# A change to a kernel

A Trainium2 kernel in Tile. Each change is traced through the code before it is run; then its result is given, and at the end why.

## The inputs

The reference program's inputs, by name, type and shape:

~~~text
L0_attn_x: float32 [16, 512, 128]
L0_attn_ln_g: float32 [128]
L0_attn_ln_b: float32 [128]
L0_attn_Wq: float32 [128, 128]
L0_attn_bq: float32 [128]
L0_attn_Wk: float32 [128, 128]
L0_attn_bk: float32 [128]
L0_attn_Wv: float32 [128, 128]
L0_attn_bv: float32 [128]
L0_attn_Wp: float32 [128, 128]
L0_attn_Wo: float32 [128, 128]
L0_attn_bo: float32 [128]
L0_attn_u_bias: float32 [16, 8]
L0_attn_v_bias: float32 [16, 8]
L0_ffn_k0: bool [256, 512]
L0_ffn_k1: bool [512, 512]
L0_ffn_k2: bool [512, 128]
L0_ffn_s0: float32 []
L0_ffn_s1: float32 []
L0_ffn_s2: float32 []
~~~

## The kernel

This version passes the check below. Parts that the changes do not touch are left out, as marked.

~~~python
import math
from contextlib import ExitStack, nullcontext
import concourse.bass as bass
import concourse.tile as tile
from concourse import mybir
from concourse.masks import make_identity
from concourse._compat import with_exitstack
F32 = mybir.dt.float32
F32R = mybir.dt.float32r
F16 = mybir.dt.float16
BF16 = mybir.dt.bfloat16
U8 = mybir.dt.uint8
I32 = mybir.dt.int32
AF = mybir.ActivationFunctionType
ALU = mybir.AluOpType
AX = mybir.AxisListType
B, S, D, H, DH = 16, 512, 128, 16, 8
P = 128
NC = S // P
DF = 512
NF = DF // P
VW = DH + 1
EPS = 1e-5
ORDERED = {mybir.EngineType.PE, mybir.EngineType.DVE, mybir.EngineType.Activation}
NU = P // 4
UL = 8
NL = NU // UL
UP = NU // 2
NQ = S // 4
LO_OFF, UP_OFF = S - 4, P - 4
WIN = LO_OFF + P
WIND = UP_OFF + P
PAD = P + 1
STEPS = "N0- A0 B0 G1- H1- X0- F0 Y0- T1- N1- V G0 X1- A1 Y1- H0 T0 B1 F1"
L0, L1 = 96, 96 + DH
_OTHERS = ((slice(0, L0), slice(0, L0)), (slice(L1, P), slice(L0, P - DH)))
EARLY = 9
ORDER = (*_OTHERS, (slice(L0, L1), slice(P - DH, P)))
LN_MAX = 11.5
X_MUL, W0_MUL, W1_MUL = 2.0 ** 11, 2.0 ** -4, 2.0 ** -9
def next_place(places, shape):
    tile, at = places
    n = math.prod(shape)
    places[1] += n
    dims = " ".join(f"d{i}" for i in range(len(shape)))
    sizes = {f"d{i}": m for i, m in enumerate(shape)}
    return tile[:, at : at + n].rearrange(f"p ({dims}) -> p {dims}", **sizes)
def attention_order():
    cycles = UP // 2
    last = H * NU // 2
    for c in range(last + 1 + cycles):
        for step in STEPS.split():
            if step == "V":
                if c > cycles:
                    yield "V", *divmod(c - 1 - cycles, cycles)
                elif c < cycles:
                    yield "W", c
                continue
            late = step.endswith("-")
            if late <= c < last + late:
                yield step[0], 2 * (c - late) + int(step[1])
@with_exitstack
def rel_attention_and_binary_ffn(
    ctx: ExitStack,
    tc: tile.TileContext,
    x,
    ln_g,
# ... lines 68 to 72 left out
    Wv,
    bv,
    Wp,
    Wo,
    bo,
    u_bias,
# ... lines 79 to 87 left out
):
    nc = tc.nc
    scale = DH ** -0.5
    const = ctx.enter_context(tc.tile_pool(name="const", bufs=1))
    dram = ctx.enter_context(tc.tile_pool(name="dram", bufs=1, space=bass.MemoryType.DRAM))
    def cst(name, shape, dt=F32):
        return const.tile(shape, dt, tag=name, name=name)
    def scr(name, shape, dt):
        return dram.tile(shape, dt, tag=name, name=name)
    qu_scr = scr("qu_scr", [4, DH * H, B // 2, 2, S, 2], F16)
    qv_scr = scr("qv_scr", [4, DH * H, 5, NL, NC, UL, B], F16)
    k_scr = scr("k_scr", [4, DH * H, B, S], F16)
    p_scr = scr("p_scr", [4, DH * H, 2, WIN + 4], F16)
    pd_scr = scr("pd_scr", [4, DH * H, 2, 2, WIND + 1], F16)
    v_scr = scr("v_scr", [P, B, H, NC * VW], F32)
    sum_scr = scr("sum_scr", [H, DH, B, 2 * P], F32)
    rden_scr = scr("rden_scr", [H, B, 2 * P], F32)
    early_scr = scr("early_scr", [EARLY * DH, B, 2 * P], F32)
    res_scr = scr("res_scr", [B, S, D], F32)
    Q_PARTS, P_PARTS, K_PARTS = ((0, 3), (1, 2)), ((0, 2), (1, 3)), ((0, 2), (1, 3))
    ident = cst("ident", [P, P])
    ident_b = cst("ident_b", [P, P], BF16)
    sel = cst("sel", [P, P])
    wo_sb = cst("wo_sb", [P, D])
    e_scale = cst("e_scale", [P, 1])
    f_c = cst("f_c", [P, 1])
    k_flat = [cst(f"k_{n}", [P, 4 * S + 2], F16) for n in range(2)]
    k_t = [t[:, : 4 * S].rearrange("p (g j) -> p g j", g=4) for t in k_flat]
    win = [cst(f"win_{n}", [P, 2, WIN], F16) for n in range(2)]
    win_d = [cst(f"win_d_{n}", [P, 2, WIND], F16) for n in range(2)]
    q_t = [cst(f"q_{n}", [P, 16, S], F16) for n in range(2)]
    qc_t = [t[:, :4].rearrange("p g (n i m) -> p g n i m", n=2, m=2) for t in q_t]
    qp_t = [t[:, 4:12].rearrange("p (s r) (a u b) -> p s r a u b", s=2, a=NC, u=UL) for t in q_t]
    qd_t = [t[:, 12:].rearrange("p (t r) (a u b) -> p t r a u b", t=2, a=NC, u=UL) for t in q_t]
    v_t = [cst(f"v_{n}", [P, B * NC * VW], F32) for n in range(2)]
    early = ctx.enter_context(tc.tile_pool(name="early", bufs=1))
    wk = ctx.enter_context(tc.tile_pool(name="wk", bufs=2))
    psa = ctx.enter_context(tc.tile_pool(name="psa", bufs=1, space=bass.MemoryType.PSUM))
    e_t = [None, early.tile([P, B, NC, NC, 64], F32, tag="e_1", name="e_1")]
    a_t = psa.tile([P, 2, 2 * P], F32, tag="a", name="a_t")
    a_flat = a_t.rearrange("p g i -> p (g i)")
    sums = [early.tile([P, B, 2 * P], F32, tag="sums", name="sums")]
    spare = sums[0].rearrange("p b (n i) -> p (b n i)", n=2).rearrange("p (n i) -> p n i", i=S)
    places = [e_t[1].bitcast(F16).rearrange("p b c a i -> p (b c a i)"), 0]
    def load_head(h, m):
        src = p_scr.rearrange("t (d h) s j -> (t d) h s j", h=H)[:, h]
        src_d = pd_scr.rearrange("t (d h) s n j -> (t d) h s n j", h=H)[:, h]
        def load(n):
            rows_n = slice(32 * n, 32 * n + 32)
            nc.sync.dma_start(
                k_t[m][rows_n], k_scr.rearrange("t (d h) b j -> (t d) h b j", h=H)[:, h, n::4, :]
            )
            nc.sync.dma_start(win[m][rows_n], src[:, :, 3 - n : 3 - n + WIN])
            r, side = n // 2, n % 2
            nc.sync.dma_start(win_d[m][rows_n], src_d[:, side, :, 1 - r : 1 - r + WIND])
        return [lambda n=n: load(n) for n in range(4)]
    def load_values(h, m):
        nc.sync.dma_start(v_t[m].rearrange("p (b f) -> p b f", b=B), v_scr[:, :, h])
    def load_queries(h, l):
# ... lines 147 to 149 left out
        def load(n):
            rows_n = slice(32 * n, 32 * n + 32)
            nc.sync.dma_start(
                qc_t[m][rows_n, :, n // 2].rearrange("p g i m -> p g (i m)"),
# ... lines 154 to 162 left out
            )
        return [lambda n=n: load(n) for n in range(4)]
    with ExitStack() as pre:
        setup = pre.enter_context(tc.tile_pool(name="setup", bufs=1))
        work = pre.enter_context(tc.tile_pool(name="work", bufs=2))
        psp = pre.enter_context(tc.tile_pool(name="psp", bufs=1, space=bass.MemoryType.PSUM))
        q_banks = psp.tile([P, 2, S], F32, tag="q", name="q_banks")
        p_banks = [psp.tile([P, S], F32, tag=f"p_{n}", name=f"p_{n}") for n in range(5)]
        F_BANKS = (2, 3, 4)
        turns = {}
        def psw(name, banks=(0, 1)):
            turns[banks] = turns.get(banks, 0) + 1
            return p_banks[banks[turns[banks] % len(banks)]]
        def sts(name, shape, dt=F32):
            return setup.tile(shape, dt, tag=name, name=name)
        def load(name, src, shape, dt=F32):
            t = sts(name, shape, dt)
            nc.sync.dma_start(t, src)
            return t
        def row(src):
            return src.rearrange("(o d) -> o d", o=1)
        xn_all = {}
        XB = 6
        RB = 3
        SPAN = 13.4
        def load_x(b):
            xn_all[b] = work.tile([P, NC, D], F32, tag="xn", name=f"xn_{b}", bufs=XB)
            nc.sync.dma_start(xn_all[b], x[b].rearrange("(c p) d -> p c d", p=P))
# ... lines 191 to 197 left out
        s_cols = sts("s_cols", [P, 3])
        for n, src in enumerate((s0, s1)):
            nc.sync.dma_start(s_cols[:, n : n + 1], src.partition_broadcast(P))
        k1_r = load("k1_r", k1.rearrange("(t p) f -> p t f", p=P), [P, NF, DF], U8)
        load_x(1)
# ... lines 203 to 207 left out
        nc.sync.dma_start(rows[0:1, 0, :], row(bq))
        for n, src in ((1, u_bias), (2, v_bias)):
            nc.sync.dma_start(rows[n : n + 1, 0, :], src.rearrange("h (o d) -> o h d", o=1))
        nc.sync.dma_start(rows[3:4, 1, :], row(bk))
        gb = sts("gb", [2, P])
        for n, src in enumerate((ln_g, ln_b)):
            nc.sync.dma_start(gb[n : n + 1, :], row(src))
        pe_sb = k_t[1][:, 2:].bitcast(F32).rearrange("p g j -> p (g j)")
        nc.sync.dma_start(pe_sb, peT)
        load_x(2)
        wv_sb = load("wv_sb", Wv, [P, D])
        bo_sb = load("bo_sb", bo.partition_broadcast(P), [P, D])
        for b in range(3, XB):
            load_x(b)
        bv_col = sts("bv_col", [P, 1])
        for dst, src in ORDER:
            nc.sync.dma_start(wo_sb[dst], Wo[src])
            nc.sync.dma_start(bv_col[dst], bv[src].rearrange("(d o) -> d o", o=1))
        make_identity(nc, ident)
        nc.gpsimd.tensor_copy(ident_b, ident)
        nc.gpsimd.tensor_copy(
            sel.rearrange("p (r w) -> p r w", w=32),
            ident.rearrange("p (r w) -> p r w", w=32)[:, :, DH : DH + 1].to_broadcast([P, 4, 32]),
        )
        st1 = sts("st1", [P, B, NC, 2])
        once = cst("once", [P, B, NC])
        def norm(b):
            xn = xn_all[b]
            for c in range(NC):
                bn = work.tile([P, 6], F32, tag="bn", name=f"bn_{b}_{c}", bufs=4)
                nc.vector.bn_stats(bn, xn[:, c, :])
                nc.vector.bn_aggr(st1[:, b, c, :], bn)
            var = st1[:, b, :, 1]
            v, r, t = (
                work.tile([P, 2, NC], F32, tag=name, name=f"{name}_{b}")
                for name in ("var", "root", "step")
            )
            nc.vector.tensor_scalar(v[:, 0], var, EPS, None, ALU.add)
            nc.vector.tensor_scalar(v[:, 1], var, 1.0 + EPS, EPS * EPS, ALU.mult, ALU.add)
            nc.scalar.activation(r, v, AF.Sqrt)
            nc.vector.reciprocal(r, r)
            nc.vector.tensor_tensor(t, v, r, ALU.mult)
            nc.vector.tensor_tensor(t, t, r, ALU.mult)
            nc.vector.tensor_scalar(t, t, -0.5, 1.5, ALU.mult, ALU.add)
            nc.vector.tensor_tensor(r, r, t, ALU.mult)
            for c in range(NC):
                nc.vector.tensor_scalar(
                    xn[:, c, :], xn[:, c, :], st1[:, b, c, 0:1], r[:, 1, c : c + 1], ALU.subtract, ALU.mult
                )
            nc.vector.tensor_tensor(t[:, 0], v[:, 1], r[:, 1], ALU.mult)
            nc.vector.tensor_tensor(once[:, b], t[:, 0], r[:, 0], ALU.mult)
        norm(0)
        sgn = sts("sgn", [P, 3])
        tmp3 = sts("tmp3", [P, 3])
        w_mul = sts("w_mul", [P, 3])
        kd = k_t[1][:, :2].bitcast(F32).rearrange("p g j -> p (g j)")
        w0_sb = sts("w0_sb", [P, 1, DF], F16)
        w1_sb = next_place(places, [NF, DF])
# ... lines 266 to 268 left out
        nc.vector.tensor_tensor(sgn[:, :2], sgn[:, :2], tmp3[:, :2], ALU.subtract)
        nc.vector.tensor_scalar(w_mul[:, 0:1], sgn[:, 0:1], 2.0 * W0_MUL, None, ALU.mult)
        nc.vector.tensor_scalar(w_mul[:, 1:2], sgn[:, 1:2], 2.0 * W1_MUL, None, ALU.mult)
        nc.vector.tensor_scalar(w_mul[:, 2:3], sgn[:, 1:2], -W1_MUL, None, ALU.mult)
        nc.vector.tensor_tensor(kd, k0_r[:, 0, :], k0_r[:, 1, :], ALU.subtract)
        nc.vector.tensor_scalar(w0_sb[:, 0, :], kd, w_mul[:, 0:1], None, ALU.mult)
        for t in range(NF):
            nc.scalar.activation(
                w1_sb[:, t, :], k1_r[:, t, :], AF.Identity, bias=w_mul[:, 2:3], scale=w_mul[:, 1:2]
            )
        def last_weights():
            nc.vector.tensor_tensor(tmp3[:, :2], s_cols[:, :2], sgn[:, :2], ALU.mult)
            nc.vector.tensor_tensor(f_c, tmp3[:, 0:1], tmp3[:, 1:2], ALU.mult)
            nc.vector.tensor_tensor(f_c, f_c, s_cols[:, 2:3], ALU.mult)
            nc.vector.tensor_scalar(f_c, f_c, 4.0 / (X_MUL * W0_MUL * W1_MUL), None, ALU.mult)
            nc.scalar.activation(w2_sb, k2_r, AF.Copy, bias=-1.0, scale=2.0)
        wq_d, wk_d, wp_d = (sts(name, [P, D]) for name in ("wq_d", "wk_d", "wp_d"))
# ... lines 286 to 288 left out
        def by_feature(t):
            return t.rearrange("p (h d) -> p d h", d=DH)
        def of_feature(t):
            return t.rearrange("p (d h) -> p d h", h=H)
        def vectors():
            for n in range(2):
                nc.gpsimd.tensor_copy(of_feature(rows_d[:, n]), by_feature(rows[:, n]))
            for dst, src in ((wp_d, wp_sb), (wq_d, wq_sb), (wk_d, wk_sb)):
                before = nc.gpsimd.tensor_copy(of_feature(dst), by_feature(src))
            with tc.issue_after(before.ins):
                clear()
            pt = psw("ptr_rows")
            for n in range(2):
                nc.tensor.transpose(pt[:, 4 * n : 4 * n + 4], rows_d[:, n], ident[:4, :4])
            nc.tensor.transpose(pt[:, 8:10], gb, ident[:2, :2])
            with tc.issue_after(first_split[0].ins):
                nc.vector.tensor_copy(cols, pt[:, :10])
# ... lines 306 to 312 left out
        b_cols = sts("b_cols", [P, 3])
        nc.gpsimd.memset(ab, 1.0)
        def absolute():
            for dst, src in (
                (w_abs[:, 0, :], wq_sb),
                (w_abs[:, 1, :], wk_sb),
                (w_abs[:, 2, :], wp_sb),
                (rows_abs, rows),
                (t_abs[:, 0:2], cols[:, 8:10]),
            ):
                nc.scalar.activation(dst, src, AF.Abs)
            nc.vector.tensor_scalar(t_abs[:, 2:3], t_abs[:, 0:1], LN_MAX, t_abs[:, 1:2], ALU.mult, ALU.add)
            nc.vector.tensor_scalar(ab[:, 0], ab[:, 1], t_abs[:, 2:3], None, ALU.mult)
        def powers():
            pb = psw("bounds")
            w = w_abs.rearrange("p n d -> p (n d)")
            nc.tensor.matmul(pb[:, : 2 * D], lhsT=ab[:, 0], rhs=w[:, : 2 * D], start=True, stop=False)
            nc.tensor.matmul(
                pb[:, : 2 * D],
                lhsT=ab[:4, 1],
                rhs=rows_abs.rearrange("p n d -> p (n d)"),
                start=False,
                stop=True,
            )
            nc.tensor.matmul(
                pb[:, 2 * D : 3 * D], lhsT=ab[:, 1], rhs=w[:, 2 * D :], start=True, stop=True
            )
# ... lines 340 to 356 left out
        def positions():
            pp = psw("pp")
            nc.tensor.matmul(pp, lhsT=wp_d, rhs=pe_sb, start=True, stop=True)
            hi, lo = [t[:, PAD : PAD + S] for t in p_half]
            nc.scalar.copy(hi, pp)
            nc.vector.tensor_tensor(lo, pp, hi, ALU.subtract)
        def windows():
            for n in range(2):
                for part in P_PARTS[n]:
                    for side, x0, d0 in ((0, PAD, PAD + S - P + 2), (1, 0, PAD - P + 1)):
                        nc.sync.dma_start(p_scr[part, :, side], p_half[n][:, x0 : x0 + WIN + 4])
                        for t in range(2):
                            nc.sync.dma_start(
                                pd_scr[part, :, side, t], p_half[n][:, d0 - 2 * t : d0 - 2 * t + WIND + 1]
                            )
        after = [next_place(places, [NL * NC, UL, B]) for _ in range(2)]
# ... lines 373 to 383 left out
        def clear():
            for t in v_b:
                nc.gpsimd.memset(t, 1.0)
            for t in p_half + qu_t:
                nc.gpsimd.memset(t, 0.0)
        def clear_queries(b):
            nc.gpsimd.memset(q_t[b % 2][:, 2 * (b // 2) : 2 * (b // 2) + 2].bitcast(F32), 0.0)
        x2T, flipped = {}, {}
        x2T_places = [spare[:, 2], spare[:, 3], kd, pe_sb]
        def halves_to(src, n, hi, lo):
            nc.scalar.activation(hi, src, AF.Identity, bias=b_cols[:, n : n + 1])
            for r in range(4) if len(src.shape) == 4 else [slice(None)]:
                nc.vector.scalar_tensor_tensor(
                    lo[:, r], src[:, r], b_cols[:, n : n + 1], hi[:, r], ALU.add, ALU.subtract
                )
        def transposed2(b):
            pt = psw(f"pt2_{b}")
            for c in range(NC):
                nc.tensor.transpose(pt[:, c * P : (c + 1) * P], xn_all[b][:, c, :], ident)
            acts[b, 0] = [parts(b, 0)]
            split(pt, *acts[b, 0][0], relu=False)
            flipped[b] = pt
            if b + XB < B:
                load_x(b + XB)
            if b:
                with_bias(b)
        def with_bias(b):
            x2T[b] = x2T_places[b % 4]
            nc.scalar.activation(x2T[b], flipped.pop(b), AF.Identity, bias=b_c, scale=g_c)
# ... lines 413 to 430 left out
        def project_k(b):
            pk = psw(f"pk_{b}")
            nc.tensor.matmul(pk, lhsT=wk_d, rhs=x2T[b], start=True, stop=True)
            hv = [work.tile([P, S], F16, tag=f"hv{m}", name=f"hv{m}_{b}", bufs=3) for m in range(2)]
            halves_to(pk, 2, *hv)
            for m in range(2):
                for part in K_PARTS[m]:
                    nc.sync.dma_start(k_scr[part, :, b, :], hv[m])
# ... lines 439 to 454 left out
        def next_quads():
            for n in range(2):
                first = qv_all[n][:, 0].rearrange("p (x u) b -> p x u b", u=UL)
                end = NL * NC - NC
                nc.scalar.copy(after[n][:, :, : UL - 1], first[:, :, 1:])
                nc.scalar.copy(after[n][:, :end, UL - 1], first[:, NC:, 0])
                nc.scalar.copy(after[n][:, end : end + NC - 1, UL - 1], first[:, 1:NC, 0])
                nc.vector.memset(after[n][:, end + NC - 1, UL - 1], 0.0)
        def quads_stored(l):
            for n in range(2):
                src = qv_all[n].rearrange("p r (l q) b -> p r l (q b)", l=NL)[:, :, l]
                last = after[n].rearrange("p (l a) u b -> p l (a u b)", l=NL)[:, l]
                for part in Q_PARTS[n]:
                    dst = qv_scr[part].rearrange("f r l a u b -> f r l (a u b)")[:, :, l]
                    nc.sync.dma_start(dst[:, :4], src)
                    nc.sync.dma_start(dst[:, 4], last)
        acts, first_split = {}, []
        LAST = B - 1
        last_parts = {n: [[next_place(places, [S]) for _ in range(2)] for _ in range(NF)] for n in (1, 2)}
        last_res = next_place(places, [2 * S]).bitcast(F32)
        def split(src, hi, lo, relu):
            if relu:
                nc.scalar.activation(hi, src, AF.Relu)
                return nc.vector.scalar_tensor_tensor(lo, src, 0.0, hi, ALU.max, ALU.subtract)
            else:
                nc.scalar.activation(hi, src, AF.Copy, scale=X_MUL)
                nc.vector.scalar_tensor_tensor(lo, src, X_MUL, hi, ALU.mult, ALU.subtract)
        def parts(b, layer, f=0):
            if b == LAST and layer > 0:
                return last_parts[layer][f]
            if layer == 0 and b % 6 < 2:
                both = spare[:, b % 6].bitcast(F16).rearrange("p (m i) -> p m i", m=2)
                return [both[:, m] for m in range(2)]
            return [
                work.tile([P, S], F16, tag=f"h{layer}{m}", name=f"h{layer}{m}_{b}_{f}", bufs=(4, 5, 4)[layer])
                for m in "hl"
            ]
# ... lines 492 to 504 left out
        def ffn_split(b, layer, f, ph):
            part = parts(b, layer + 1, f)
            last = split(ph, *part, relu=True)
            if (b, layer, f) == (0, 0, NF - 1):
                first_split.append(last)
            acts.setdefault((b, layer + 1), []).append(part)
        def ffn_layer(b, layer, f):
            ph = psw(f"ph{layer}_{b}_{f}", F_BANKS)
            ffn_products(b, layer, f, ph)
            ffn_split(b, layer, f, ph)
        def ffn_residual(b):
            res = last_res if b == LAST else spare[:, 4 + b % (RB + 1)]
            rows_of = res.rearrange("p (c d) -> p c d", c=NC)
            nc.sync.dma_start(rows_of, x[b].rearrange("(c p) d -> p c d", p=P))
            last = nc.gpsimd.tensor_tensor(
                rows_of, rows_of, bo_sb.unsqueeze(1).to_broadcast([P, NC, D]), ALU.add
            )
            if 2 <= b < 10:
                with tc.issue_after(last.ins):
                    for n in range(2):
                        clear_queries(2 * (b - 2) + n)
            acts[b, 3] = res
# ... lines 527 to 540 left out
        def ffn_out(b):
            res = acts[b, 3]
            by_row = once[:, b]
            nc.vector.tensor_scalar(by_row, by_row, f_c, None, ALU.mult)
            for c in range(NC):
                cs = slice(c * D, (c + 1) * D)
                nc.vector.scalar_tensor_tensor(
                    res[:, cs], a_flat[:, cs], by_row[:, c : c + 1], res[:, cs], ALU.mult, ALU.add
                )
            nc.sync.dma_start(
                res_scr[b].rearrange("(c p) d -> p c d", p=P), res.rearrange("p (c d) -> p c d", c=NC)
            )
        def biases():
            pt = psw("pt_bias")
            nc.tensor.matmul(
                pt[:, :D], lhsT=bv_col.to_broadcast([P, P]), rhs=wo_sb, start=True, stop=True
            )
            nc.vector.tensor_tensor(bo_sb, pt[:, :D], bo_sb, ALU.add)
        def split_beside(f):
            part, whole = parts(LAST, 2, f), spare[:, f % 2]
            nc.scalar.activation(whole, a_flat, AF.Relu)
            nc.gpsimd.tensor_copy(part[0], whole)
            nc.gpsimd.tensor_tensor(part[1], whole, part[0], ALU.subtract)
            acts[LAST, 2].append(part)
# ... lines 565 to 599 left out
        def more():
            nonlocal turn
            turn += rate
            if not queue:
                for do in stores.pop(0) if stores else ():
                    do()
            while turn >= 1 and queue:
                queue.pop(0)()
                turn -= 1
# ... lines 609 to 614 left out
        for b in range(LAST):
# ... lines 616 to 620 left out
            more()
            for n in ((0, 1), (2, 3))[b] if b < 2 else (b + 2,):
                if n < B:
                    ffn_residual(n)
# ... lines 625 to 628 left out
    big = big_end.enter_context(tc.tile_pool(name="big", bufs=1))
    with ExitStack() as att:
        ps = att.enter_context(tc.tile_pool(name="ps", bufs=1, space=bass.MemoryType.PSUM))
        s_t = [
            [ps.tile([P, 2, NC, 4, B], F32, tag=f"s_{n}_{m}", name=f"s_{n}_{m}") for m in range(2)]
            for n in range(3)
        ]
        t_t = ps.tile([P, 4, 2, P], BF16, tag="t", name="t_t")
        t_bank = t_t.rearrange("p n f i -> p (n f i)").bitcast(F32).rearrange("p (g i) -> p g i", g=2)
        manual = ExitStack()
        manual.enter_context(tc.manual_schedule(engines=ORDERED))
        def scores(n, half, st):
            side_m, u = st["m"], st["u"]
            sp = st["ps"][half]
            blocks = sp.rearrange("p c a r b -> p (c a) r b")
            kt = k_t[side_m]
            m = (u // UL) % 2
            qc = qc_t[m].rearrange("p g n (a i) m -> p g n a i m", a=NC)
            qp, qd = qp_t[m], qd_t[m]
            ul = u % UL
            for c in (2 * half, 2 * half + 1):
                for g in range(4):
                    nc.tensor.matmul(
                        sp[:, c % 2, :, :, 4 * g : 4 * g + 4].rearrange("p a r (n m) -> p n (a r) m", m=2),
                        lhsT=kt[:, g, c * P : (c + 1) * P],
                        rhs=qc[:, g, :, :, 4 * ul : 4 * ul + 4].rearrange("p n a r m -> p n a (r m)"),
                        start=(c % 2 == 0 and g == 0),
                        stop=False,
                        skip_group_check=True,
                    )
            for side, off, dist in ((0, LO_OFF, range(-1, -NC, -1)), (1, UP_OFF, range(1, NC))):
                for d in dist:
                    cs = [c for c in (2 * half, 2 * half + 1) if 0 <= c - d < NC]
                    if not cs:
                        continue
                    x0 = (cs[0] % 2) * NC + cs[0] - d
                    y0 = off + d * P - 4 * u
                    nc.tensor.matmul(
                        blocks[:, x0 : x0 + (NC + 1) * (len(cs) - 1) + 1 : NC + 1],
                        lhsT=win[side_m][:, side, y0 : y0 + P],
                        rhs=qp[:, side, :, cs[0] - d : cs[-1] - d + 1, ul, :].rearrange(
                            "p r a b -> p a r b"
                        ),
                        start=False,
                        stop=False,
                        skip_group_check=True,
                    )
            for t in range(2):
                x0 = 2 * half
                nc.tensor.matmul(
                    blocks[:, x0 : x0 + NC + 2 : NC + 1, 2 * t : 2 * t + 2],
                    lhsT=win_d[side_m][:, t, UP_OFF - 4 * u : WIND - 4 * u],
                    rhs=qd[:, t, :, 2 * half : 2 * half + 2, ul, :].rearrange("p r a b -> p a r b"),
                    start=False,
                    stop=False,
                    skip_group_check=True,
                )
        def flat(t):
            return t.rearrange("p c a r b -> p c (a r b)")
        def max_first(n, st):
            st["max"] = wk.tile([P, 2 * P], BF16, tag="m", name=f"m_{n}", bufs=3)
            nc.vector.tensor_reduce(
                st["max"], flat(st["ps"][0]).rearrange("p c x -> p x c"), AX.X, ALU.max
            )
        def max_second(n, st, c):
            nc.vector.tensor_tensor(st["max"], flat(st["ps"][1])[:, c], st["max"], ALU.max)
        def transposed(n, st):
            st["pt"] = t_t[:, 0]
            for f in range(2):
                nc.tensor.transpose(st["pt"][:, f, :], st["max"][:, f * P : (f + 1) * P], ident_b)
        def max_over_rows(n, st):
            st["nm"] = wk.tile([P, 2], BF16, tag="nm", name=f"nm_{n}")
            nc.vector.tensor_reduce(st["nm"], st["pt"], AX.X, ALU.max, negate=True)
        def exponentials(n, st, half):
            for f in range(2):
                nc.tensor.matmul(
                    flat(st["ps"][half])[:, :, f * P : (f + 1) * P],
                    lhsT=st["nm"][:, f : f + 1].to_broadcast([P, P]),
                    rhs=ident_b.unsqueeze(1).to_broadcast([P, 2, P]),
                    start=False,
                    stop=(f == 1),
                    skip_group_check=True,
                )
            i0 = 4 * (st["u"] % UP)
            cs = slice(2 * half, 2 * half + 2)
            nc.scalar.activation(
                st["eT"][:, :, cs, :, i0 : i0 + 4].rearrange("p b c a r -> p (c a) b r"),
                st["ps"][half].rearrange("p c a r b -> p (c a) b r"),
                AF.Exp,
                scale=e_scale,
            )
        def weighted(pair, k):
            half, g, c = k // (2 * NC), k // NC % 2, k % NC
            if g == 0 and c == 0:
                pair[half] = wk.tile([P, 2, 2 * P], F32, tag="av", name=f"av_{pair['n']}_{half}")
            at_end = pair["n"] == 2 * H - 1
            bank = free_bank if at_end and g else a_t
            for r in range(4):
                b = 8 * half + 2 * r + g
                v0 = (b * NC + c) * VW
                nc.tensor.matmul(
                    bank[32 * r : 32 * r + VW, g],
                    lhsT=v_t[pair["m"]][:, v0 : v0 + VW],
                    rhs=pair["eT"][:, b, c],
                    start=(c == 0),
                    stop=(c == NC - 1),
                    skip_group_check=True,
                )
            if c == NC - 1:
                nc.scalar.copy(pair[half][:, g], bank[:, g])
        free_bank = s_t[2][0].rearrange("p c a r b -> p c (a r b)")
        all_sums = sums[0]
        def rows_of_head(h):
            f0 = L0 if h == H - 1 else h * DH if h * DH < L0 else (h + 1) * DH
            return slice(f0, f0 + DH)
        def last_sums(pair, half, g):
            av = pair[half][:, g]
            dens = t_bank[:, 1]
            nc.tensor.matmul(dens, lhsT=sel, rhs=av, start=True, stop=True)
            inv = wk.tile([P, 2 * P], F32, tag="o", name=f"inv_{pair['n']}_{half}_{g}")
            nc.vector.reciprocal(inv, dens)
            nc.vector.tensor_tensor(av, av, inv, ALU.mult)
        def moved(pair, half, gs, engines):
            for r in range(4):
                b = 8 * half + 2 * r
                engines[r % len(engines)].dma_start(
                    all_sums[rows_of_head(pair["h"]), b + gs[0] : b + gs[-1] + 1],
                    pair[half][32 * r : 32 * r + DH, gs[0] : gs[-1] + 1],
                )
        def side_queue(n):
            return nc.gpsimd if n < 2 * H - 3 else nc.sync
        def stored_sums(pair, half):
            h, up, n = pair["h"], pair["up"], pair["n"]
            av, queue = pair[half], side_queue(n)
            den = wk.tile([P, S // 32], F32, tag="den", name=f"den_{n}_{half}", bufs=4)
            queue.dma_start(den, av[DH::32].rearrange("p g i -> p (g i)"))
            for r in range(4):
                b = 8 * half + 2 * r
                queue.dma_start(sum_scr[h, :, b : b + 2, :], av[32 * r : 32 * r + DH])
            bs = slice(8 * half, 8 * half + 8)
            def inverted():
                nc.vector.reciprocal(den, den)
                return inverse_stored() if n == 2 * H - 2 else inverse_stored
            def inverse_stored():
                queue.dma_start(rden_scr[h, bs].rearrange("b (q m) -> (b q) m", q=16), den)
                if half == 1:
                    return lambda: divided(pair, B)
                if n == 2 * H - 2:
                    return lambda: divided(pair, B // 2)
            return inverted
        def divided(pair, nb):
            h, up, queue = pair["h"], pair["up"], side_queue(pair["n"])
            raw, rden = (
                wk.tile([P, 2 * P], F32, tag=name, name=f"{name}_{pair['n']}", bufs=1)[: DH * nb]
                for name in ("raw", "rden")
            )
            queue.dma_start(raw, sum_scr[h, :, :nb])
            queue.dma_start(rden, rden_scr[h, :nb].unsqueeze(0).to_broadcast([DH, nb, 2 * P]))
            nc.gpsimd.tensor_tensor(raw, raw, rden, ALU.mult)
            if up and h < EARLY:
                dst = early_scr[h * DH : (h + 1) * DH]
            else:
                dst = all_sums[rows_of_head(h)]
            def stored():
                queue.dma_start(dst[:, :nb], raw)
            return stored
        def half_rows(a, up, m, bs=slice(0, B)):
            return a[bs].rearrange("b (k m u i) d -> m u i (b k) d", k=2, m=2, u=2)[m, up]
        def res_rows(t, up, b, store=None):
            for m in range(2):
                rows_m = t[64 * m : 64 * m + 64].rearrange("p (k d) -> p k d", d=D)
                if store is None:
                    nc.sync.dma_start(rows_m, half_rows(res_scr, up, m, slice(b, b + 1)))
                else:
                    nc.sync.dma_start(half_rows(out, up, m, slice(b, b + 1)), rows_m)
        first_res = {}
        def load_first(b):
            if b < B:
                first_res[b] = wk.tile([P, 2 * P], F32, tag="o", name=f"o_{b}")
                res_rows(first_res[b], 0, b)
        def products(dst, b):
            for x in range(2):
                nc.tensor.matmul(
                    dst[:, x * D : (x + 1) * D],
                    lhsT=all_sums[:, b, x * P : (x + 1) * P],
                    rhs=wo_sb,
                    start=True,
                    stop=True,
                )
        def first_output(b, free):
            products(a_t[:, free], b)
            def added():
                t = first_res.pop(b)
                nc.vector.tensor_tensor(t, a_t[:, free], t, ALU.add)
                res_rows(t, 0, b, store=True)
                load_first(b + 2)
            return added
        last_res = q_t[0].bitcast(F32)
        out_banks = [
            s_t[n][m].rearrange("p c a r b -> p (c a r b)") for n, m in ((0, 0), (0, 1), (1, 0), (1, 1), (2, 1))
        ]
        def load_last():
            for bs in (slice(0, B // 2), slice(B // 2, B)):
                for m in range(2):
                    nc.sync.dma_start(
                        last_res[64 * m : 64 * m + 64, bs].rearrange("p b (k d) -> p (b k) d", d=D),
                        half_rows(res_scr, 1, m, bs),
                    )
        def last_output(b0, step):
            out_banks.append(out_banks.pop(0))
            po = out_banks[-1].rearrange("p (b i) -> p b i", b=2)
            bs = slice(b0, b0 + step + 1, step)
            for x in range(2):
                products(po[:, x], b0 + step * x)
            nc.vector.tensor_tensor(last_res[:, bs], po, last_res[:, bs], ALU.add)
            for b in (b0, b0 + step) if step > 1 else (slice(b0, b0 + 2),):
                b = b if step == 1 else slice(b, b + 1)
                for m in range(2):
                    (nc.sync, nc.scalar)[m].dma_start(
                        half_rows(out, 1, m, b),
                        last_res[64 * m : 64 * m + 64, b].rearrange("p b (k d) -> p (b k) d", d=D),
                    )
        e_t[0] = big.tile([P, B, NC, NC, 64], F32, tag="e_0", name="e_0")
        loads = [(h, 2 * up + l) for up in range(2) for h in range(H) for l in range(2)]
        units, pairs, later, due, filled, loading, outputs = {}, {}, [], [], [], [], []
        quads_stored(2)
        for op, n, *k in attention_order():
            if op == "A":
                pair = n // UP
                up, h = divmod(pair, H)
                u = UP * up + n % UP
                if n % UP == 0:
                    pairs[pair] = {"n": pair, "h": h, "up": up, "m": pair % 2, "eT": e_t[pair % 2]}
                if n == 2:
                    quads_stored(3)
                units[n] = {"m": pair % 2, "u": u, "eT": pairs[pair]["eT"], "ps": s_t[n % 3]}
                scores(n, 0, units[n])
                nl = n // UL + 1
                if n % UL == 1 and 2 <= nl < len(loads):
                    loading += load_queries(*loads[nl])
                if n % UP == 1 and nl + 1 < len(loads):
                    loading += load_head(loads[nl + 1][0], (n // UP + 1) % 2)
                if n % UP == 4:
                    loading.append(lambda h=h, m=n // UP % 2: load_values(h, m))
                for _ in range(min(2, len(loading))):
                    loading.pop(0)()
            elif op == "B":
                scores(n, 1, units[n])
                if n % 2 and outputs:
                    filled.append(first_output(*outputs.pop(0)))
            elif op == "F":
                max_first(n, units[n])
                if filled and n % 2 and n > UP * H:
                    filled.pop()()
                if n % 2 == 0:
                    due = [more for more in (do() for do in due) if more]
            elif op in "GH":
                max_second(n, units[n], "GH".index(op))
            elif op == "T":
                transposed(n, units[n])
            elif op == "N":
                max_over_rows(n, units[n])
            elif op == "X":
                exponentials(n, units[n], 0)
                if filled and n % 2 == 0 and n < UP * H:
                    filled.pop()()
            elif op == "Y":
                exponentials(n, units.pop(n), 1)
            elif op == "W":
                beside.pop(0)()
                if n % 2 == 1:
                    filled.append(beside.pop(0))
            else:
                k, pair = k[0], pairs[n]
                if n == 2 * H - 2 and k == 3:
                    manual.close()
                    manual.enter_context(tc.manual_schedule(engines=ORDERED | {mybir.EngineType.SP}))
                if n == 2 * H - 1 or (n == 2 * H - 2 and k == 7):
                    due = [more for more in (do() for do in due) if more]
                if n == 2 * H - 1 and k == 0:
                    last_sums(pairs[n - 1], 1, 1)
                    moved(pairs[n - 1], 1, (0, 1), [nc.sync])
                for m in range(2):
                    weighted(pair, 2 * k + m)
                if n == 2 * H - 1:
                    if k % 2 == 0 and k:
                        last_sums(pair, *divmod(k // 2 - 1, 2))
                    continue
                if k == 0 and n == H + 1:
                    load_first(0)
                    load_first(1)
                if k % 4 == 3 and H < n < H + 9:
                    outputs.append((2 * (n - H - 1) + k // 4, 0))
                if k == 1 and n == H + 11:
                    nc.sync.dma_start(all_sums[: EARLY * DH], early_scr)
                if n < 2 * H - 2:
                    if k % 4 == 2 and later:
                        due.append(later.pop(0))
                    if k % 4 == 3:
                        later.append(stored_sums(pair, k // 4))
                elif k in (2, 4):
                    due.append(later.pop(0))
                elif k == 3:
                    later.append(stored_sums(pair, 0))
                    load_last()
                elif k == 6:
                    last_sums(pair, 1, 0)
        pair = pairs[2 * H - 1]
        moved(pair, 0, (0, 1), [nc.sync, nc.scalar])
        last_output(0, 1)
        last_sums(pair, 1, 1)
        moved(pair, 1, (0,), [nc.sync, nc.scalar])
        last_output(2, 1)
        moved(pair, 1, (1,), [nc.sync, nc.scalar])
        last_output(4, 1)
        last_output(6, 1)
        for b in (8, 12, 9, 13):
            last_output(b, 2)
        manual.close()
    big_end.close()
_NAMES = [
    "L0_attn_x", "L0_attn_ln_g", "L0_attn_ln_b", "L0_attn_Wq", "L0_attn_bq", "L0_attn_Wk",
    "L0_attn_bk", "L0_attn_Wv", "L0_attn_bv", "L0_attn_Wp", "L0_attn_Wo", "L0_attn_bo",
    "L0_attn_u_bias", "L0_attn_v_bias", "L0_ffn_k0", "L0_ffn_k1", "L0_ffn_k2", "L0_ffn_s0",
    "L0_ffn_s1", "L0_ffn_s2",
]
def _encoding():
    import numpy as np
    div = np.exp(np.arange(0, D, 2, dtype=np.float32) * np.float32(-math.log(10000.0) / D))
    ang = (np.arange(S, dtype=np.float32)[:, None] * div.astype(np.float32)).astype(np.float64)
    pe = np.stack([np.sin(ang), np.cos(ang)], axis=-1).reshape(S, D)
    return np.ascontiguousarray(pe.T.astype(np.float32))
def kernel(**inputs):
    import numpy as _np
    import concourse.bacc as _bacc
    import concourse.tile as _tile
    from concourse import mybir as _mybir
    from concourse.bass_utils import run_bass_kernel_spmd as _run
    nc = _bacc.Bacc("TRN2", target_bir_lowering=False, num_devices=1)
    arrays, args = {}, []
    def give(name, a):
        arrays[name] = a
        args.append(nc.dram_tensor(name, a.shape, _mybir.dt.from_np(a.dtype), kind="ExternalInput").ap())
# ... lines 972 to 975 left out
    args.append(nc.dram_tensor("out_0_dram", (B, S, D), F32, kind="ExternalOutput").ap())
    with _tile.TileContext(nc) as tc:
        rel_attention_and_binary_ffn(tc, *args)
    r = _run(nc, [arrays], core_ids=[0])
    return r.results[0]["out_0_dram"]
~~~

## The check

Each version is built for the chip and then run in the instruction-level simulator with its race detector on. The run must end, and the outputs must be finite and agree with the reference within bounds. A version can fail by a data race, a semaphore race, a deadlock, NaN or inf, wrong values, a read of memory that it has not written, or a refusal by the build. The simulator fills memory that was never written with NaN and refuses most reads of bytes that still belong to an earlier tile. Tile gives a tile its slot at its first write; tiles of one tag take their slots in the order in which the code first writes them, while other ready work may be reordered; a deadlock over slots is found when the kernel is built.

## Change 1, to the kernel above

~~~diff
--- before.py
+++ after.py
@@ -32,10 +32,7 @@
 WIND = UP_OFF + P
 PAD = P + 1
 STEPS = "N0- A0 B0 G1- H1- X0- F0 Y0- T1- N1- V G0 X1- A1 Y1- H0 T0 B1 F1"
-L0, L1 = 96, 96 + DH
-_OTHERS = ((slice(0, L0), slice(0, L0)), (slice(L1, P), slice(L0, P - DH)))
 EARLY = 9
-ORDER = (*_OTHERS, (slice(L0, L1), slice(P - DH, P)))
 LN_MAX = 11.5
 X_MUL, W0_MUL, W1_MUL = 2.0 ** 11, 2.0 ** -4, 2.0 ** -9
 def next_place(places, shape):
@@ -107,7 +104,6 @@
     Q_PARTS, P_PARTS, K_PARTS = ((0, 3), (1, 2)), ((0, 2), (1, 3)), ((0, 2), (1, 3))
     ident = cst("ident", [P, P])
     ident_b = cst("ident_b", [P, P], BF16)
-    sel = cst("sel", [P, P])
     wo_sb = cst("wo_sb", [P, D])
     e_scale = cst("e_scale", [P, 1])
     f_c = cst("f_c", [P, 1])
@@ -220,15 +216,10 @@
         for b in range(3, XB):
             load_x(b)
         bv_col = sts("bv_col", [P, 1])
-        for dst, src in ORDER:
-            nc.sync.dma_start(wo_sb[dst], Wo[src])
-            nc.sync.dma_start(bv_col[dst], bv[src].rearrange("(d o) -> d o", o=1))
+        nc.sync.dma_start(wo_sb, Wo)
+        nc.sync.dma_start(bv_col, bv.rearrange("(d o) -> d o", o=1))
         make_identity(nc, ident)
         nc.gpsimd.tensor_copy(ident_b, ident)
-        nc.gpsimd.tensor_copy(
-            sel.rearrange("p (r w) -> p r w", w=32),
-            ident.rearrange("p (r w) -> p r w", w=32)[:, :, DH : DH + 1].to_broadcast([P, 4, 32]),
-        )
         st1 = sts("st1", [P, B, NC, 2])
         once = cst("once", [P, B, NC])
         def norm(b):
@@ -719,10 +710,14 @@
             )
         def weighted(pair, k):
             half, g, c = k // (2 * NC), k // NC % 2, k % NC
+            at_end = pair["n"] == 2 * H - 1
             if g == 0 and c == 0:
-                pair[half] = wk.tile([P, 2, 2 * P], F32, tag="av", name=f"av_{pair['n']}_{half}")
-            at_end = pair["n"] == 2 * H - 1
-            bank = free_bank if at_end and g else a_t
+                pair[half] = (
+                    last_av[:, half]
+                    if at_end
+                    else wk.tile([P, 2, 2 * P], F32, tag="av", name=f"av_{pair['n']}_{half}")
+                )
+            bank = t_bank if at_end and g else a_t
             for r in range(4):
                 b = 8 * half + 2 * r + g
                 v0 = (b * NC + c) * VW
@@ -736,25 +731,10 @@
                 )
             if c == NC - 1:
                 nc.scalar.copy(pair[half][:, g], bank[:, g])
-        free_bank = s_t[2][0].rearrange("p c a r b -> p c (a r b)")
+        last_av = k_t[0].bitcast(F32).rearrange("p (h q) i -> p h q i", h=2)
         all_sums = sums[0]
         def rows_of_head(h):
-            f0 = L0 if h == H - 1 else h * DH if h * DH < L0 else (h + 1) * DH
-            return slice(f0, f0 + DH)
-        def last_sums(pair, half, g):
-            av = pair[half][:, g]
-            dens = t_bank[:, 1]
-            nc.tensor.matmul(dens, lhsT=sel, rhs=av, start=True, stop=True)
-            inv = wk.tile([P, 2 * P], F32, tag="o", name=f"inv_{pair['n']}_{half}_{g}")
-            nc.vector.reciprocal(inv, dens)
-            nc.vector.tensor_tensor(av, av, inv, ALU.mult)
-        def moved(pair, half, gs, engines):
-            for r in range(4):
-                b = 8 * half + 2 * r
-                engines[r % len(engines)].dma_start(
-                    all_sums[rows_of_head(pair["h"]), b + gs[0] : b + gs[-1] + 1],
-                    pair[half][32 * r : 32 * r + DH, gs[0] : gs[-1] + 1],
-                )
+            return slice(h * DH, (h + 1) * DH)
         def side_queue(n):
             return nc.gpsimd if n < 2 * H - 3 else nc.sync
         def stored_sums(pair, half):
@@ -824,9 +804,10 @@
                 load_first(b + 2)
             return added
         last_res = q_t[0].bitcast(F32)
-        out_banks = [
-            s_t[n][m].rearrange("p c a r b -> p (c a r b)") for n, m in ((0, 0), (0, 1), (1, 0), (1, 1), (2, 1))
-        ]
+        out_banks = [s_t[n][m].rearrange("p c a r b -> p (c a r b)") for n in (2, 0, 1) for m in range(2)]
+        wo_last = (
+            win[0].rearrange("p s j -> p (s j)")[:, : 4 * (D + 1)].bitcast(F32).rearrange("p (h d) -> p h d", h=2)
+        )
         def load_last():
             for bs in (slice(0, B // 2), slice(B // 2, B)):
                 for m in range(2):
@@ -834,23 +815,64 @@
                         last_res[64 * m : 64 * m + 64, bs].rearrange("p b (k d) -> p (b k) d", d=D),
                         half_rows(res_scr, 1, m, bs),
                     )
-        def last_output(b0, step):
+        def load_wo_last():
+            nc.gpsimd.memset(wo_last[:, :, :D], 0.0)
+            for n in range(2):
+                nc.vector.tensor_reduce(wo_last[:, n, D : D + 1], ident[:, DH::32], AX.X, ALU.add)
+                for r in range(4):
+                    nc.gpsimd.dma_start(
+                        wo_last[32 * r : 32 * r + DH, n, :D], Wo[rows_of_head(H - 2 + n)]
+                    )
+        def next_bank():
             out_banks.append(out_banks.pop(0))
-            po = out_banks[-1].rearrange("p (b i) -> p b i", b=2)
-            bs = slice(b0, b0 + step + 1, step)
+            return out_banks[-1]
+        def rest(b):
+            ps_b = next_bank().rearrange("p (b i) -> p b i", b=2)
+            n = (H - 1 if b < B // 2 else H - 2) * DH
+            for m in range(2):
+                for x in range(2):
+                    nc.tensor.matmul(
+                        ps_b[:, m, x * D : (x + 1) * D],
+                        lhsT=all_sums[:n, b + m, x * P : (x + 1) * P],
+                        rhs=wo_sb[:n],
+                        start=True,
+                        stop=True,
+                    )
+            nc.vector.tensor_tensor(last_res[:, b : b + 2], ps_b, last_res[:, b : b + 2], ALU.add)
+        def direct(n, half, g):
+            av = pairs[n][half][:, g]
+            banks = [next_bank() for _ in range(4)]
             for x in range(2):
-                products(po[:, x], b0 + step * x)
-            nc.vector.tensor_tensor(last_res[:, bs], po, last_res[:, bs], ALU.add)
-            for b in (b0, b0 + step) if step > 1 else (slice(b0, b0 + 2),):
-                b = b if step == 1 else slice(b, b + 1)
-                for m in range(2):
-                    (nc.sync, nc.scalar)[m].dma_start(
-                        half_rows(out, 1, m, b),
-                        last_res[64 * m : 64 * m + 64, b].rearrange("p b (k d) -> p (b k) d", d=D),
+                for r in range(4):
+                    q = slice(32 * r, 32 * r + VW)
+                    nc.tensor.matmul(
+                        banks[r][:, 2 * D * x : 2 * D * x + D + 1],
+                        lhsT=av[q, x * P : (x + 1) * P],
+                        rhs=wo_last[q, n - 2 * H + 2],
+                        start=True,
+                        stop=True,
                     )
+            inv = wk.tile([P, 4, 2], F32, tag="inv", name=f"inv_{n}_{half}_{g}")
+            for r in range(4):
+                nc.vector.reciprocal(inv[:, r], banks[r][:, D :: 2 * D])
+            for r in range(4):
+                for x in range(2):
+                    t = last_res[:, 8 * half + 2 * r + g, x * D : (x + 1) * D]
+                    nc.vector.scalar_tensor_tensor(
+                        t, banks[r][:, 2 * D * x : 2 * D * x + D], inv[:, r, x : x + 1], t, ALU.mult, ALU.add
+                    )
+        def store_last(bs, queues):
+            for m in range(2):
+                for k in range(2) if bs.step else (slice(0, 2),):
+                    dst = out[bs].rearrange("b (k m u i) d -> m u i b k d", k=2, m=2, u=2)[m, 1][:, :, k]
+                    src = last_res[64 * m : 64 * m + 64, bs].rearrange("p b (k d) -> p b k d", d=D)[:, :, k]
+                    if not bs.step:
+                        dst, src = dst.rearrange("i b k d -> i (b k) d"), src.rearrange("i b k d -> i (b k) d")
+                    queues[m].dma_start(dst, src)
         e_t[0] = big.tile([P, B, NC, NC, 64], F32, tag="e_0", name="e_0")
         loads = [(h, 2 * up + l) for up in range(2) for h in range(H) for l in range(2)]
         units, pairs, later, due, filled, loading, outputs = {}, {}, [], [], [], [], []
+        nc.vector.memset(t_bank[:, 1], 0.0)
         quads_stored(2)
         for op, n, *k in attention_order():
             if op == "A":
@@ -905,14 +927,24 @@
                     manual.enter_context(tc.manual_schedule(engines=ORDERED | {mybir.EngineType.SP}))
                 if n == 2 * H - 1 or (n == 2 * H - 2 and k == 7):
                     due = [more for more in (do() for do in due) if more]
-                if n == 2 * H - 1 and k == 0:
-                    last_sums(pairs[n - 1], 1, 1)
-                    moved(pairs[n - 1], 1, (0, 1), [nc.sync])
                 for m in range(2):
                     weighted(pair, 2 * k + m)
                 if n == 2 * H - 1:
-                    if k % 2 == 0 and k:
-                        last_sums(pair, *divmod(k // 2 - 1, 2))
+                    if k == 1:
+                        rest(12)
+                        rest(14)
+                        direct(n - 1, 1, 0)
+                    elif k == 3:
+                        rest(0)
+                        rest(2)
+                        direct(n - 1, 1, 1)
+                        direct(n, 0, 0)
+                    elif k == 5:
+                        rest(4)
+                        rest(6)
+                        direct(n, 0, 1)
+                        store_last(slice(0, 4), [nc.sync, nc.sync])
+                        store_last(slice(4, 8), [nc.sync, nc.sync])
                     continue
                 if k == 0 and n == H + 1:
                     load_first(0)
@@ -931,19 +963,16 @@
                 elif k == 3:
                     later.append(stored_sums(pair, 0))
                     load_last()
-                elif k == 6:
-                    last_sums(pair, 1, 0)
-        pair = pairs[2 * H - 1]
-        moved(pair, 0, (0, 1), [nc.sync, nc.scalar])
-        last_output(0, 1)
-        last_sums(pair, 1, 1)
-        moved(pair, 1, (0,), [nc.sync, nc.scalar])
-        last_output(2, 1)
-        moved(pair, 1, (1,), [nc.sync, nc.scalar])
-        last_output(4, 1)
-        last_output(6, 1)
-        for b in (8, 12, 9, 13):
-            last_output(b, 2)
+                elif k == 7:
+                    rest(8)
+                    rest(10)
+                elif k == 0:
+                    load_wo_last()
+        direct(2 * H - 1, 1, 0)
+        store_last(slice(8, B, 2), [nc.sync, nc.scalar])
+        direct(2 * H - 1, 1, 1)
+        for b in (9, 13):
+            store_last(slice(b, b + 3, 2), [nc.sync, nc.scalar])
         manual.close()
     big_end.close()
 _NAMES = [
~~~

### Trace

1. Hunks in order.
- `L0`, `L1`, `ORDER` and the tile `sel` are removed.
- `wo_sb` and `bv_col` are loaded unpermuted, and the `sel` copy goes.
- `weighted`: pair 31 copies into `last_av`; its g=1 bank is `t_bank`, not `free_bank`.
- `last_av` is a view of `k_t[0]`; `rows_of_head` is `h*8..h*8+8`; `last_sums` and `moved` go.
- `out_banks` holds all six `s_t` banks, order (2,0),(2,1),(0,0),(0,1),(1,0),(1,1); `wo_last` is a view of `win[0]`.
- New: `load_wo_last`, `next_bank`, `rest`, `direct` (tag `inv`), `store_last`, a memset of `t_bank[:, 1]`.
- The V steps of pairs 30 and 31 and the tail call these.

2. Timeline. UP=16, cycles=8, last=256. Cycle c issues A/B of units 2c and 2c+1; V gives `divmod(c-9, 8)`. Pair 30 has k=0 at c=249 and k=7 at c=256. Pair 31 has k=0..7 at c=257..264. Units 496..511 (pair 31, m=1) run A in c=248..255. The late steps run up to c=256.

3. Does `rest(8)`, `rest(10)` hit a live score bank? At c=256 the steps before V are `G1- H1- X0- Y0- T1- N1-`; after V come `X1-` and `Y1-` for unit 511. Unit 511 uses `s_t[511 % 3]` = `s_t[1]`. Unit 510 uses `s_t[0]` and has X and Y before V. `next_bank` returns `s_t[2][0]`, then `s_t[2][1]`. Those belong to unit 509, whose `X1-`, `Y1-` ran at c=255. Both are free. The next calls come at c=258, after unit 511 is done.

4. `last_av` shape and lifetime. `k_t[0]` is [P,4,512] fp16; as fp32 it is [P,4,256], and `p (h q) i -> p h q i` gives [P,2,2,256]. `last_av[:, half]` is [P,2,256], the shape of `av`. The tile row is 2050 fp16 = 4100 bytes = 1025 words, so the row step is whole in fp32; the removed-line-free `pe_sb` bitcasts `k_t[1]` with that same row. `k_t[0]` is last read by pair 30's scores at c=247. `load_head` at n=481 has nl=61 and loads m=1; at n=497, nl+1=64 is not below `len(loads)`=64, so nothing reloads side 0. First write: pair 31 k=1, c=258.

5. `wo_last`. WIN=636; `win[0]` flat is 1272 fp16; the slice is 4·129=516 fp16 = 258 fp32 = [P,2,129]. Written at pair 30 k=0 (`elif k == 0`, reached since n=30 is not below 30), c=249, after the last read at c=247. The memset covers columns 0..127 on all partitions. `ident[:, DH::32]` is columns 8, 40, 72, 104; the sum is 1 on those partitions, so column 128 selects the denominator row 32r+8. The DMAs are fp32 to fp32 into rows 32r..32r+7 after the memset, ordered by tile tracking. n=0 is head 14, n=1 head 15, and `n - 2*H + 2` gives 0 for pair 30 and 1 for pair 31. In `direct`, row 8 adds nothing to columns 0..127.

6. Are all bytes of the g=1 bank written? `nc.scalar.copy(pair[half][:, g], bank[:, g])` reads 128 partitions; the matmuls write only 32r..32r+8. `t_t` is 1024 bf16 = 512 fp32; `transposed` writes `t_t[:, 0]`, the first 128 words only. `t_bank[:, 1]` is words 256..511, covered by `nc.vector.memset(t_bank[:, 1], 0.0)`, a 4-byte VectorE write into PSUM. The last T and N run at c=256, before first use at c=259 (k=2). Each r starts with `start=(c == 0)` on its own quadrant; the Trainium skill, "PSUM — Partial Sum Buffer", states that groups in different quadrants of a bank are independent.

7. `rest` inputs. For b≥8, n=112: heads 0..13. Pair 29 (head 13): half 0 is queued at c=244, moved to `due` at c=247. Half 1 is queued at c=248, moved at pair 30 k=2 (c=251). Step F0 runs `due` in c≤255: `inverted` c=252, `inverse_stored` 253, `divided(pair, B)` 254, `stored` 255. So rows 104..111 are issued before `rest(8)` at c=256. Rows 0..71 come back from `early_scr` at pair 27 k=1; EARLY·DH=72 is the same in both layouts.
For b<8, n=120: head 14 also. `stored_sums(pair, 0)` at c=252, to `due` at c=253 (k=4). c=254: `inverted` with `inverse_stored()`. c=255: `divided(pair, 8)`. c=256 (k=7, before `weighted`): `stored`. Rows 112..119, b 0..7, are issued before `rest(0)` at c=260.

8. Do up=1 writes overwrite up=0 sums early? Pairs 25.. (h≥9) write `all_sums` directly. `outputs` fills for pairs 17..24, the last at c=152, taken by B1 of that cycle. Pair 25's V begins at c=209 by `divmod`: 25·8+9. Correcting: pair 24 k=7 is c=208, so the last output is at c=208, still ahead of pair 25's stores. Both `wo_sb` and `all_sums` use the natural order, and `biases` contracts `bv_col` with `wo_sb` in matching order.

9. Coverage. b 8..15: `rest` 8, 10, 12, 14 (heads 0..13), `direct(30,1,0/1)` (head 14), `direct(31,1,0/1)` (head 15). b 0..7: `rest` 0, 2, 4, 6 (heads 0..14), `direct(31,0,0/1)`. `pairs[31][0][:,0]` is copied at k=1, read at k=3; g=1 copied k=3, read k=5; half 1 copied k=5 and k=7, read after the loop. `pairs[30][1]` is complete at c=256. `store_last(0..4)`, `(4..8)` follow `rest(6)` and `direct(31,0,1)`. Even b 8..14 are stored after `direct(31,1,0)`; `slice(9,12,2)`, `slice(13,16,2)` give 9, 11, 13, 15 after `direct(31,1,1)`. Every b is added once per head.

10. `direct` banks. Four consecutive entries of six are distinct, one per row tile r, so the four row tiles of one call write separate banks. Outputs: columns 0..128 and 256..384, 129 fp32, inside one bank; K=9 from partitions 0, 32, 64, 96 for both operands. `banks[r][:, D::2*D]` is columns 128 and 384. The x=1 start clears bits, not data. Across calls a bank changes row tile: at k=3 the sequence is banks (1,0),(1,1) for `rest`, then (2,0),(2,1),(0,0),(0,1), then (1,0),(1,1),(2,0),(2,1). Each reuse writes after VectorE reads of the earlier result, so it waits on those reads, which wait on the earlier matmuls. `scalar_tensor_tensor` has one PSUM input, SBUF operands from partition 0.

11. Slots. Tag `av` has 2 slots, held by `pairs[30][0]` and `[1]`; `[1]` lives until c=260, and pair 31 allocates none, so no cycle. `inv` has 2 slots, all accessors on VectorE in order. Under the SP order, stores follow their producers in program order. Space shrinks: `sel` goes, `inv` adds 32 bytes twice.

12. `store_last` shapes. Stepless: dst [64,(4·2),128]; b stride 512 rows equals 2 × k stride 256 rows, so the merge holds. Stepped: per k, [64,nb,128] on both sides, three dims.

13. `beside` and parts of the setup are left out; nothing printed shows them using removed names.

14. No fault follows from the steps. The riskiest accesses are the full-partition copy from `t_bank[:, 1]`, closed by the memset, and the row-tiled matmuls, closed by `banks = [next_bank() for _ in range(4)]`. A builder objection to the 129-column matmul stays possible but unshown. The forecast is a pass.

Verdict before the run: it passes the check (chance of passing: 72 in 100).

### Result

The version passed the check. It also gave the right result on a Trainium2 chip.

## Why change 1 passed

A near version read memory that it had not written, or went out of bounds:

~~~text
RuntimeError: Attempt to read data for psum tensor t_t_3029 (id: 14) accessed memory that's potentially conflicting with
  - p_4_111 (line 166, id: 7)
~~~

From that version to this one:

~~~diff
--- before.py
+++ after.py
@@ -873,4 +873,5 @@
         loads = [(h, 2 * up + l) for up in range(2) for h in range(H) for l in range(2)]
         units, pairs, later, due, filled, loading, outputs = {}, {}, [], [], [], [], []
+        nc.vector.memset(t_bank[:, 1], 0.0)
         quads_stored(2)
         for op, n, *k in attention_order():
~~~

The change moves pair 31's g=1 accumulation into `t_bank`: `bank = t_bank if at_end and g else a_t`. The matmuls write only `bank[32 * r : 32 * r + VW, g]`, 9 rows per quadrant, 36 of 128 partitions. The evacuation `nc.scalar.copy(pair[half][:, g], bank[:, g])` reads all 128. `t_t` is 1024 bf16, 512 fp32 words; `transposed` writes only `t_t[:, 0]`, words 0..127, and `t_bank[:, 1]` is words 256..511.

The deciding rule is the check's: the simulator refuses a read of bytes that still belong to an earlier tile. `nc.vector.memset(t_bank[:, 1], 0.0)` writes all 128 partitions under `t_t` first.

Without it the near version stops with `t_t_3029` conflicting with `p_4_111`, one of the setup's `p_banks`. The message names no reading instruction, but the only read of `t_bank[:, 1]` in the printed code is that copy, first reached at pair 31, k=3.

The same copy stands in the original kernel. There the bank was `free_bank`, `s_t[2][0]`, which `scores` writes on all 128 partitions. The original's read of `t_bank[:, 1]` followed the removed `sel` matmul, which filled 128 partitions.

`direct` reads only `slice(32 * r, 32 * r + VW)` of `last_av`, so the 92 stale rows would likely not reach the output on a chip; not run.

The trace in hindsight. Step 6 decided it: it set the 128-partition copy against the written rows and closed it with the memset.

Step 8 holds false words: "the last at c=152". Pair 24, k=7 is c = 24·8+7+9 = 208; the step corrected this itself.

Step 3's list of the steps before V at c=256 leaves out `N0-`, which touches no score bank, so its conclusion stands. Step 13 rested on left-out lines.

The result settles step 14's doubt: the builder accepts the 129-column matmul. Step 10's bank sequence at k=3 is false: eight `next_bank` calls come before it, so `rest` takes (0,0),(0,1), the first `direct` takes (1,0),(1,1),(2,0),(2,1) and the second takes (0,0),(0,1),(1,0),(1,1). Its conclusion does not depend on that order: each call still gets four distinct banks, and a reused bank is written only after the VectorE reads of its earlier result. The right result on the chip agrees with that.

To carry over. When a change points a full-partition PSUM evacuation at a different bank view, or removes the matmul that used to fill that view, check who writes every partition and column of it under that tile's name before the first read, since matmuls with few output rows leave the rest untouched.
